# A change to a kernel

A Trainium2 kernel in raw Bass. Each change is traced through the code before it is run; then its result is given, and at the end why.

## The inputs

From the reference program:

~~~python
kernel_name = 'mk_gnn_resnorm_d4_gnn_r32_4c6b42'
~~~

The reference program's inputs, by name, type and shape:

~~~text
x: float32 [3125, 256]
src: int32 [50000]
dst: int32 [50000]
edge_type_3: int32 [50000]
edge_weight: float32 [50000]
L0_gnn_W: float32 [256, 256]
L0_gnn_b: float32 [256]
L0_gnn_mag_w: float32 [1, 256]
L0_gnn_mag_b: float32 [1]
L0_gnn_attn_w: float32 [1, 512]
L1_gnn_Win: float32 [256, 256]
L1_gnn_b_in: float32 [256]
L1_gnn_Wq: float32 [3, 256, 256]
L1_gnn_bq: float32 [3, 256]
L1_gnn_Wk: float32 [3, 256, 256]
L1_gnn_bk: float32 [3, 256]
L1_gnn_Wv: float32 [3, 256, 256]
L1_gnn_bv: float32 [3, 256]
L1_gnn_Eemb: float32 [3, 3, 256]
L1_gnn_Wo: float32 [3, 256, 256]
L1_gnn_bo: float32 [3, 256]
L1_gnn_ln_g: float32 [3, 256]
L1_gnn_ln_b: float32 [3, 256]
L1_gnn_W1: float32 [256, 256]
L1_gnn_b1: float32 [256]
L1_gnn_W2: float32 [256, 256]
L1_gnn_b2: float32 [256]
L2_gnn_W: float32 [256, 256]
L2_gnn_att_src: float32 [8, 32]
L2_gnn_att_dst: float32 [8, 32]
L2_gnn_bias: float32 [256]
L2_gnn_gamma: float32 [256]
L2_gnn_beta: float32 [256]
~~~

## The kernel

This version passes the check below. Parts that the changes do not touch are left out, as marked.

~~~python
from contextlib import ExitStack, contextmanager
import concourse.bass as bass
from concourse import mybir
ALU = mybir.AluOpType
ACT = mybir.ActivationFunctionType
AX = mybir.AxisListType
F32 = mybir.dt.float32
BF16 = mybir.dt.bfloat16
I32 = mybir.dt.int32
P = 128
N, D, E = 3125, 256, 50000
NT = -(-N // P)
NP = NT * P
LASTN = N - (NT - 1) * P
RT = 392
# ... lines 16 to 34 left out
CS = 64
CB = 4
NCB = RT * P // (CS * CB)
# ... lines 38 to 50 left out
def linker(eng, sem):
    count = [0]
    def link(ins):
        count[0] += 1
        ins.then_inc(sem, 1)
        eng.wait_ge(sem, count[0])
    return link
# ... lines 58 to 98 left out
            dve.tensor_copy(K["row"][:, :], K["i_row"][:, :]).then_inc(s["chain"], 1)
# ... lines 100 to 102 left out
def loop_linker(eng, sem, i, per):
    count = [0]
    def link(ins):
        count[0] += 1
        assert count[0] <= per
        ins.then_inc(sem, 1)
        eng.wait_ge(sem, i * per + count[0])
    return link
def sort_prepare(dve, K, B, s):
    W, T, SB, TG, full = B["W"], B["T"], B["SB"], B["TG"], [P, RT]
# ... lines 113 to 116 left out
    link = linker(dve, s["chain"])
# ... lines 118 to 146 left out
        link(dve.scalar_tensor_tensor(out=junk[:, g % 2, :], in0=til[:, 1, :], scalar=tcol[:, g:g + 1],
                                      in1=K["ones"][:, 0:1].broadcast_to([P, SB]), op0=ALU.is_le, op1=ALU.mult,
                                      accum_out=bt[:, g:g + 1]))
# ... lines 150 to 173 left out
    dve.sem_inc(s["placed"], 1)
# ... lines 175 to 187 left out
def scatter(pool, rec, placei, rawrec, sc, top=None):
# ... lines 189 to 200 left out
    for q in range(2):
        pool.wait_ge(sc[q], 128 * ((RT // 8 + 1 - q) // 2))
def sort_tables(nc, K, tag, T, W, rec, oth, kl, trow, pairs, mtab=None, ohtab=None):
    TG, NQ, FULL = -(-T // P), T // QB, T // P
    with ExitStack() as ctx:
        def sb(name, shape, dt=F32):
            return ctx.enter_context(nc.sbuf_tensor(f"{tag}_{name}", shape, dt))
# ... lines 208 to 213 left out
        with phase(nc, tag + "c", "load kl turned cp kb st0 st1 done rowf") as (block, s):
            st = [s["st0"], s["st1"]]
            @block.sync
            def _(sp):
                sp.dma_start(recs[:, :, :].rearrange("p j c -> p (j c)"),
                             rec.rearrange("(p j) c -> p (j c)", p=P)).then_inc(s["load"], 16)
# ... lines 220 to 229 left out
                else:
                    for n in range(W + 1):
# ... lines 232 to 234 left out
                        sp.dma_start(ohtab[n:n + 1, FULL * P * P:T * P].rearrange("a (t e) -> (a t) e", e=P),
                                     ohr[0:T - FULL * P, n % 2, FULL, :]).then_inc(st[n % 2], 16)
# ... lines 237 to 239 left out
            def _(dve):
# ... lines 241 to 257 left out
                dve.tensor_copy(oth[:, :], recs[:, :, 0]).then_inc(s["done"], 1)
# ... lines 259 to 263 left out
                for g in range(TG):
                    w = min(P, T - g * P)
                    dve.wait_ge(s["turned"], g + 1)
# ... lines 267 to 270 left out
                if mtab is not None:
                    for g in range(TG):
                        w = min(P, T - g * P)
                        ins = dve.tensor_tensor(kb[0:w, 0, g, :], kT[0:w, g, :], kT[0:w, g, :], ALU.mult)
                    ins.then_inc(s["kb"], 1)
                else:
                    for n in range(W + 1):
                        if n >= 2:
                            dve.wait_ge(st[n % 2], 32 * (n // 2))
                        dve.tensor_scalar(ohr[:, n % 2, :, :], kT[:, :, :], float(n) if n < W else 0.0, None,
                                          ALU.is_equal if n < W else ALU.is_lt).then_inc(s["kb"], 1)
            @block.tensor
            def _(pe):
                pe.wait_ge(s["kl"], 1)
                for g in range(TG):
                    w = min(P, T - g * P)
                    pe.transpose(ps_k[g][0:w, :], kl[:, g * P:g * P + w], K["ident"][:, :]).then_inc(s["turned"], 1)
def type_counts(nc, K, cnttab):
    NH, W3, NB, full = NP // LO, TYPES * LO, RT // BT, [P, RT]
    with ExitStack() as ctx:
        def sb(name, shape, dt=F32):
            return ctx.enter_context(nc.sbuf_tensor(f"tc_{name}", shape, dt))
# ... lines 293 to 297 left out
        with phase(nc, "tc", "chain hot cnt hist st") as (block, s):
            @block.vector
            def _(dve):
# ... lines 301 to 307 left out
                with dve.Fori(0, NB // 2) as i:
                    for par in range(2):
                        j = i * (2 * BT) + par * BT
                        dve.wait_ge(s["cnt"], i * 2 + par + 1)
                        dve.tensor_tensor(oh_hi[:, par], K["row"][:, 0:NH].unsqueeze(1).broadcast_to([P, BT, NH]),
                                          hi[:, bass.ds(j, BT)].unsqueeze(2).broadcast_to([P, BT, NH]),
                                          ALU.is_equal).then_inc(s["hot"], 1)
                        dve.tensor_tensor(oh_lo[:, par], K["row"][:, 0:W3].unsqueeze(1).broadcast_to([P, BT, W3]),
                                          tlo[:, bass.ds(j, BT)].unsqueeze(2).broadcast_to([P, BT, W3]),
                                          ALU.is_equal).then_inc(s["hot"], 1)
# ... lines 318 to 320 left out
            def _(pe):
                pe.sem_inc(s["cnt"], 2)
                pe.matmul(ps_h[0:NH, 0:W3], K["zero"][:, 0:NH], K["zero"][:, 0:W3], start=True, stop=False,
                          skip_group_check=True)
                with pe.Fori(0, NB // 2) as i:
                    for par in range(2):
                        pe.wait_ge(s["hot"], i * 4 + par * 2 + 2)
# ... lines 328 to 337 left out
def rotation_place(dve, K, B, s):
    rec, none, place, act_f, a, b, c, half_pi, tot, nbi, nbf, placei, batches = (B[n] for n in "rec none place act_f a b c half_pi tot nbi nbf placei batches".split())
    link = linker(dve, s["chain"])
# ... lines 341 to 345 left out
    link(dve.scalar_tensor_tensor(out=b[:, :], in0=a[:, :], scalar=-PI2_A, in1=K["raw_w"][:, :],
                                  op0=ALU.mult, op1=ALU.add))
    link(dve.scalar_tensor_tensor(out=a[:, :], in0=a[:, :], scalar=-PI2_B, in1=b[:, :],
                                  op0=ALU.mult, op1=ALU.add))
    link(dve.tensor_scalar(a[:, :], a[:, :], -TWO_PI / 2, TWO_PI / 2, ALU.max, ALU.min))
    dve.scalar_tensor_tensor(out=c[:, :], in0=a[:, :], scalar=-1.0, in1=a[:, :], op0=ALU.mult,
                             op1=ALU.max).then_inc(s["sin"], 2)
    link(dve.tensor_copy(rec[:, :, 0], K["raw_src"][:, :]))
    link(dve.tensor_copy(rec[:, :, 1], K["raw_dst"][:, :]))
    dve.memset(tot[:, 1:2], 1.0).then_inc(s["pads"], 1)
    dve.wait_ge(s["sins"], 2)
    link(dve.scalar_tensor_tensor(out=rec[:, :, 2], in0=b[:, :], scalar=-2.0, in1=b[:, :],
                                  op0=ALU.mult, op1=ALU.mult))
    link(dve.scalar_tensor_tensor(out=rec[:, :, 3], in0=b[:, :], scalar=2.0, in1=c[:, :],
                                  op0=ALU.mult, op1=ALU.mult))
    link(dve.tensor_tensor(a[:, :], rec[:, :, 0], rec[:, :, 1], ALU.min))
    link(dve.tensor_scalar(act_f[:, :], a[:, :], float(D), None, ALU.is_lt))
    link(dve.memset(b[:, :], 1.0))
    link(dve.tensor_tensor_scan(place[:, :], b[:, :], act_f[:, :], 0.0, ALU.mult, ALU.add))
    dve.tensor_copy(tot[:, 0:1], place[:, RT - 1:RT]).then_inc(s["pads"], 1)
    dve.wait_ge(s["mm"], 1)
    link(dve.tensor_scalar(place[:, :], place[:, :], B["ps_y"][:, 0:1], -1.0 - 2.0 * P * RT, ALU.add, ALU.add))
# ... lines 368 to 375 stand in the diff
    dve.sem_inc(s["nb"], 1)
def rotation_angles(act, K, B, s):
    a, b, c, half_pi = (B[n] for n in "a b c half_pi".split())
    act.wait_ge(s["sin"], 1)
    act.activation(b[:, :], a[:, :], ACT.Sin, scale=0.5).then_inc(s["sins"], 1)
    act.wait_ge(s["sin"], 2)
    act.activation(c[:, :], c[:, :], ACT.Sin, bias=half_pi[:, 0:1], scale=-0.5).then_inc(s["sins"], 1)
def rotation_count(pe, K, B, s):
    tot, ps_y = (B[n] for n in "tot ps_y".split())
    pe.wait_ge(s["pads"], 2)
    pe.matmul(ps_y[:, 0:1], K["later"][:, :], tot[:, 0:1], start=True, stop=True, skip_group_check=True)
    pe.matmul(ps_y[:, 1:2], K["ones"][:, :], tot[:, 0:1], start=True, stop=True,
              skip_group_check=True).then_inc(s["mm"], 1)
def rotation_blank(sp, K, B, s):
# ... lines 390 to 397 stand in the diff
    link = linker(dve, s["chain2"])
    dve.wait_ge(s["iota"], 2)
    link(dve.tensor_scalar(kc[:, 1:2], kc[:, 0:1], CS - 1, None, ALU.bitwise_and))
    for v in range(LV):
        link(dve.tensor_scalar(ki[:, 1, :], ki[:, 0, :], CS - 1, v, ALU.bitwise_and, ALU.logical_shift_right))
        link(dve.tensor_copy(kf[:, :], ki[:, 1, :]))
        link(dve.tensor_scalar(kc[:, 2:3], kc[:, 1:2], v, None, ALU.logical_shift_right))
        link(dve.tensor_scalar(kc[:, 3:4], kc[:, 2:3], 1, None, ALU.bitwise_and))
        link(dve.tensor_copy(kcf[:, 0:2], kc[:, 2:4]))
        link(dve.tensor_scalar(kcf[:, 2:3], kcf[:, 0:1], -1.0, None, ALU.add))
        link(dve.tensor_scalar(mask[:, v, :], kf[:, :], kcf[:, 2:3], kcf[:, 1:2], ALU.is_equal, ALU.mult))
        link(dve.tensor_scalar(kcf[:, 2:3], kcf[:, 0:1], 1.0, None, ALU.add))
        link(dve.tensor_scalar(kcf[:, 3:4], kcf[:, 1:2], -1.0, 1.0, ALU.mult, ALU.add))
        link(dve.tensor_scalar(maskT[:, v, :], kf[:, :], kcf[:, 2:3], kcf[:, 3:4], ALU.is_equal, ALU.mult))
    link(dve.tensor_scalar(rc[:, 0:1], K["col"][:, :], float(CS), None, ALU.is_ge))
    link(dve.tensor_scalar(rc[:, 1:2], rc[:, 0:1], 2.0, -1.0, ALU.mult, ALU.add))
# ... lines 414 to 430 stand in the diff
                                      op0=ALU.mult, op1=ALU.add))
# ... lines 432 to 438 stand in the diff
        link(dve.tensor_tensor(alpha[:, :], w[:, 4, :], C1, ALU.mult))
        link(dve.scalar_tensor_tensor(out=beta[:, :], in0=SN, scalar=rc[:, 1:2], in1=w[:, 4, :],
# ... lines 441 to 564 stand in the diff
            return ctx.enter_context(nc.sbuf_tensor(f"or_{name}", shape, dt))
        def pb(name, shape):
            return ctx.enter_context(nc.psum_tensor(f"or_{name}", shape, F32))
        full, LV = [P, RT], (CS - 1).bit_length()
        B = dict(
            rec=sb("rec", [P, RT, 4]), none=sb("none", [P, RT // 2, 4]), place=sb("rplace", full), placei=sb("rplacei", full, I32),
            act_f=sb("act_f", full), a=sb("a", full), b=sb("b", full), c=sb("c", full), half_pi=sb("half_pi", [P, 1]),
# ... lines 572 to 580 stand in the diff
            ps_y=pb("psy", [P, D]))
        temps = dict(i_t=sb("i_t", full, I32), blk=sb("blk", full), place=sb("place", full), here=sb("here", [P, 3, RT]),
                     run=sb("run", [P, 3, RT]))
        sorts = []
        for i, given in enumerate((by_target, by_source)):
            W, T = given["W"], given["T"]
            SB, TG = NP // W, -(-T // P)
            q = given["tag"]
            sorts.append(dict(
                given, **temps, SB=SB, TG=TG, placei=sb(q + "placei", full, I32), rawrec=sb(q + "rawrec", [P, RT, 2], I32),
                padrec=sb(q + "padrec", [P, T, 2], I32), cnt=sb(q + "cnt", [P, SB]), til=sb(q + "til", [P, 4, SB]),
                til_i=sb(q + "til_i", [P, 2, SB], I32), tcol=sb(q + "tcol", [P, TG]), bt=sb(q + "bt", [P, TG]),
# ... lines 593 to 599 stand in the diff
            names += "".join(f" {given['tag']}_{n}" for n in each.split())
        with phase(nc, "or", names, K["marks"]) as (block, s):
            sems = [{n: s[f"{q['tag']}_{n}"] for n in each.split()} for q in sorts]
            sc = K["marks"]
            @block.gpsimd
            def _(pool):
                ki, kc = B["ki"], B["kc"]
# ... lines 607 to 613 stand in the diff
                for q, t, pair in zip(sorts, sems, (sc[2:4], sc[4:6])):
                    pool.wait_ge(t["padst"], 16)
                    pool.wait_ge(t["placed"], 1)
                    scatter(pool, q["rec"], q["placei"], q["rawrec"], pair)
            @block.sync
            def _(sp):
                rotation_blank(sp, K, B, s)
                for q, t in zip(sorts, sems):
                    sort_store(sp, q, t)
                rotation_fetch(sp, K, B, s)
                for t in sems:
                    sp.wait_ge(t["row"], 16)
# ... lines 626 to 642 left out
def segment_sums(nc, tag, K, H, W, htab, adtab, estab, blocks, quads, ohtab, oth, kl, accT, selftab):
    HC = max(1, H // 4)
    H4 = H // HC
    M = H4 * NBD
    S2 = 2 if H > 1 else 1
    C = S2 * H
# ... lines 649 to 653 left out
    with ExitStack() as ctx:
        def sb(name, shape, dt=F32):
            return ctx.enter_context(nc.sbuf_tensor(f"{tag}_{name}", shape, dt))
        def pb(name, shape):
            return ctx.enter_context(nc.psum_tensor(f"{tag}_{name}", shape, F32))
# ... lines 659 to 667 left out
        own, far = sb("own", [P, H]), sb("far", [P, 2])
        adp = sb("adp", [P, SPLITS, HC, TD], BF16) if S2 > 1 else None
        with ExitStack() as cp:
# ... lines 671 to 676 left out
            with phase(nc, tag + "p", "bt load bto adb esb mm cp btx consts") as (block, s):
# ... lines 678 to 687 left out
                def _(dve):
# ... lines 689 to 692 left out
                    dve.tensor_reduce(sel[:, :], K["ident"][:, :].rearrange("p (h n) -> p n h", n=NBD), AX.X,
                                      ALU.add).then_inc(s["btx"], 1)
                    link(dve.tensor_reduce(quad4[:, :], K["ident"][:, :].rearrange("p (h n) -> p h n", n=NBD), AX.X, ALU.add))
                    dve.wait_ge(s["btx"], 4)
                    dve.tensor_copy(quad[:, :].rearrange("p (h n) -> p h n", n=NBD),
                                    quad4[:, :].unsqueeze(2).broadcast_to([P, 4, NBD])).then_inc(s["btx"], 1)
                    link(dve.tensor_reduce(own[96:128, :], K["ident"][96:128, ROW0:ROW0 + SPLITS * H]
                                           .rearrange("p (s h) -> p h s", h=H), AX.X, ALU.add))
                    link(dve.tensor_scalar(far[:, 0:1], K["ident"][:, PAD:PAD + 1], -FAR, None, ALU.mult))
                    link(dve.tensor_scalar(far[:, 1:2], K["ident"][:, PAD:PAD + 1], FAR, None, ALU.mult))
# ... lines 703 to 713 left out
                    dve.tensor_scalar(bto[:, :], btx[0:DB, 1:1 + TD], K["col"][0:DB, :], None, ALU.is_equal).then_inc(s["bto"], 1)
# ... lines 715 to 735 left out
                def _(act):
                    for c in range(HC if estab is not None else 0):
                        act.wait_ge(s["mm"], HC + c + 1)
                        act.activation(est[0:M, c, :], ps_p[HC + c][0:M, 0:TD], ACT.Copy).then_inc(s["esb"], 1)
        cm = ctx.enter_context(ExitStack())
        sm = lambda name, shape, dt=F32: cm.enter_context(nc.sbuf_tensor(f"{tag}_{name}", shape, dt))
        pm = lambda name, shape: cm.enter_context(nc.psum_tensor(f"{tag}_{name}", shape, F32))
# ... lines 743 to 745 left out
        R = sm("R", [P, 2, GT, C], BF16)
# ... lines 747 to 751 left out
        B = sm("B", [P, 2, SPLITS, S2, HC, GT], BF16)
# ... lines 753 to 762 left out
        ps_y = pm("psy", [P, 3, NBD])
        with ExitStack() as rs:
            rings = [rs.enter_context(nc.semaphore(f"{tag}_ring{r}")) for r in range(RING)]
            names = ("zero clear turn row ctl peak group A adst drop keep spread sel R scale D dc lx dx exd hot E agg take grow "
                     + " ".join(f"oh{r}" for r in range(ROWS)))
            with phase(nc, tag + "m", names, rings) as (block, s):
# ... lines 769 to 797 left out
                def _(act):
# ... lines 799 to 802 left out
                    for st in range(STEPS):
# ... lines 804 to 809 left out
                        if st % PER == 1 and st >= PER + 1 and st // PER - 1 < NG:
# ... lines 811 to 814 left out
                            for lo, hi in ((0, 64), (64, 96)):
                                ins = act.activation(R[lo:hi, g % 2].rearrange("p t (q h) -> p h q t", h=H4),
# ... lines 817 to 841 left out
                def _(pe):
# ... lines 843 to 848 left out
                    for st in range(STEPS):
                        c, b = st - LAG, st - 1
                        if st < NBT:
# ... lines 852 to 854 left out
                            for u in range(4):
                                tr = pe.matmul(ps_t[ROW0:ROW0 + SPLITS * H, u, :], hg[:, st % RING, u, D:W].bitcast(BF16)[:, 0:SPLITS * H],
# ... lines 857 to 876 left out
                        if st % PER == 1 and st >= PER + 1 and st // PER - 1 < NG:
# ... lines 878 to 883 left out
                            for h in range(H4):
                                for n in range(SPLITS):
                                    mm = pe.matmul(ps_x[n * NBD:(n + 1) * NBD, h].rearrange("p s c t -> p (s c t)"),
                                                   K["identb"][0:M, h * NBD:(h + 1) * NBD],
                                                   B[0:M, g % 2, n].rearrange("p s c t -> p (s c t)"), start=True, stop=True,
                                                   skip_group_check=True)
                            mm.then_inc(s["sel"], 1)
                        if 0 <= c - 2 < NBT:
# ... lines 892 to 895 left out
                            for u in range(4):
# ... lines 897 to 902 left out
                                mm = pe.matmul(ps_g[e % 2][0:H, u, 2, :], exd[:, e % 3, u, :],
                                               hot[:, e // PER % 2, (e % PER) * 4 + u, :], start=True, stop=True,
                                               skip_group_check=True)
                            mm.then_inc(s["agg"], 1)
                            if (e + 1) % PER == 0 and (e + 1) // PER < NG:
# ... lines 908 to 911 left out
                                if H > 1:
                                    pe.matmul(ps_y[:, 0:2, :].rearrange("p v n -> p (v n)"), quad[:, :],
                                              spread[:, g % 2].rearrange("p c n -> p (c n)"), start=True, stop=True,
                                              skip_group_check=True)
# ... lines 916 to 984 left out
                                dve.tensor_tensor(hot[:, g % 2], K["row"][:, 0:NBD].unsqueeze(1).broadcast_to([P, GT, NBD]),
                                                  kl[:, g * GT:(g + 1) * GT].unsqueeze(2).broadcast_to([P, GT, NBD]),
                                                  ALU.is_equal).then_inc(s["hot"], 1)
# ... lines 988 to 1088 left out
                            ins = dve.tensor_scalar(lastT[:, q, :], K["row"][0:TQ, 0:DB], bc[:, 0, q:q + 1], bc[:, 2, q:q + 1],
                                                    ALU.is_equal, ALU.mult)
# ... lines 1091 to 1128 left out
def project(nc, tag, K, src, pieces, store=None, extra=None):
# ... lines 1130 to 1142 left out
                act.sem_inc(s["turn"], U)
                act.sem_inc(s["out"], 2)
                act.sem_inc(s["free"], U)
# ... lines 1146 to 1202 left out
                            sp.sem_inc(s["free"], 1)
# ... lines 1204 to 1216 left out
                link(dve.tensor_scalar(co[:, 0:1], K["ident"][:, 0:1], -FAR, None, ALU.mult))
                link(dve.tensor_scalar(co[:, 1:2], K["ident"][:, 1:2], 2.0 * FAR, None, ALU.mult))
                link(dve.tensor_scalar(co[:, 2:3], K["ident"][:, 2:3], -FAR, None, ALU.mult))
# ... lines 1220 to 1227 left out
        def sb(name, shape, dt=F32):
            return ctx.enter_context(nc.sbuf_tensor(f"at_{name}", shape, dt))
# ... lines 1230 to 1272 left out
                def turn(t):
                    if t >= 2:
                        pe.wait_ge(s["xT"], t - 1)
                    for k in range(2):
                        tr = pe.transpose(ps_x[t % 2][:, k, :], Hd[:, t, k * P:(k + 1) * P], K["ident"][:, :])
                    tr.then_inc(s["turn"], 1)
# ... lines 1279 to 1320 left out
def edge_attention(nc, K, kvtab, qtab, mtab, oth, kl, pairs, kv, acc):
    G, R = HEADS1, 4
    HN = G * NBS
    with ExitStack() as ctx:
        def sb(name, shape, dt=F32):
            return ctx.enter_context(nc.sbuf_tensor(f"ea_{name}", shape, dt))
# ... lines 1327 to 1339 left out
        with phase(nc, "ea", names, K["rings"]) as (block, s):
# ... lines 1341 to 1356 left out
                def fetch(b, i, r, later):
                    at = []
                    for v in range(QB // 2):
                        two = sp.value_load(pairs[0:1, bass.ds(b * (QB // 2) + v, 1)], min_val=0, max_val=SB * 256 - 1)
                        at += [(two & 255).with_bounds(min_val=0, max_val=SB - 1),
                               (two >> 8).with_bounds(min_val=0, max_val=SB - 1)]
                    if later:
                        sp.wait_ge(s["score"], b - R + 1)
                    sp.dma_start(mk[0:3, r, :], mtab[:, bass.ds(b * (QB * P), QB * P)]).then_inc(q_s[r], 16)
                    for u in range(QB):
                        sp.dma_start(qb[:, r, u, :], qtab[bass.ds(at[u], 1)].rearrange("a p c -> (a p) c")
                                     ).then_inc(q_s[r], 16)
# ... lines 1369 to 1378 left out
                def turn(b, i, r, later):
                    pe.wait_ge(kv_s[r], i * (16 * QB) + 16 * QB)
                    if later:
                        pe.wait_ge(s["kT"], b)
                    for u in range(QB):
                        for k in range(2):
                            tr = pe.transpose(ps_t[:, u, k, :], kv[:, r, u, k * P:(k + 1) * P], K["ident"][:, :])
                    tr.then_inc(s["turn"], 1)
# ... lines 1387 to 1430 left out
            def _(act):
                def spread(b, i, r, later):
# ... lines 1433 to 1435 left out
                    for k in range(2):
                        ins = act.activation(kT[:, r % 2, 2 * k:2 * k + 2], ps_t[:, 2 * k:2 * k + 2], ACT.Copy)
# ... lines 1438 to 1503 left out
                dve.tensor_tensor(hot[:, :, :], K["row"][:, 0:NBS].unsqueeze(1).broadcast_to([P, TS, NBS]),
                                  kl[:, :].unsqueeze(2).broadcast_to([P, TS, NBS]), ALU.is_equal).then_inc(s["hot"], 1)
# ... lines 1506 to 1515 left out
def attention_update(nc, K, l, H, io, acc, cnttab):
    st = K["st"]
    with ExitStack() as ctx:
        def sb(name, shape, dt=F32):
            return ctx.enter_context(nc.sbuf_tensor(f"au_{name}", shape, dt))
# ... lines 1521 to 1528 left out
        ps_m = [pb(f"psm{i}", [P, D]) for i in range(4)]
        ps_y = pb("psy", [P, D])
        with phase(nc, "au", "load mm ty tys out stat mv eps root rstd z g b relu") as (block, s):
# ... lines 1532 to 1547 left out
            def _(pe):
# ... lines 1549 to 1552 left out
                for t in range(NT):
                    if t >= 4:
                        pe.wait_ge(s["out"], t - 3)
                    nb = P // NBS
# ... lines 1557 to 1701 left out
def dense(nc, tag, K, src, w, b, dst, func):
    with nc.sbuf_tensor(f"{tag}_w", [P, 2, D], F32) as ws, nc.sbuf_tensor(f"{tag}_b", [1, D], F32) as bs:
        load(nc, tag + "l", [(ws[:, :, :], w.rearrange("(k p) n -> p k n", p=P)), (bs[:, :], b.rearrange("(a n) -> a n", a=1))])
        project(nc, tag, K, src, [(lambda k: ws[:, k, :], bs[:, :], D, lambda t, u: dst[:, bass.ds(t, 1), :], func)])
def type_rows(nc, K):
    with nc.psum_tensor("ps_ty", [P, 512], F32) as ps, phase(nc, "ty", "mm cp") as (block, s):
# ... lines 1708 to 1735 left out
def layer2_nodes(nc, K, H, tmp, asrc, adst, selfs, as3, htab, adtab, estab):
    with phase(nc, "l2n", "chain tab st") as (block, s):
# ... lines 1738 to 1749 left out
        def _(sp):
            sp.dma_start(htab[:, 0:D].rearrange("(t p) d -> p t d", p=P), H).then_inc(s["tab"], 16)
            sp.wait_ge(s["chain"], 11)
# ... lines 1753 to 1779 left out
def apply_rotations(nc, K, M, MT, H):
    ps = nc.psum_tensor("ar_ps", [P, 2, D], F32)
    with ps as ps:
        with phase(nc, "ar", "turn cp") as (block, s):
            @block.tensor
            def _(pe):
                for q in range(2):
                    for k in range(2):
                        tr = pe.transpose(ps[:, k, q * P:(q + 1) * P], M[:, q, k * P:(k + 1) * P], K["ident"][:, :])
                tr.then_inc(s["turn"], 1)
            @block.vector
            def _(dve):
                dve.wait_ge(s["turn"], 1)
                dve.tensor_copy(MT[:, :, :], ps[:, :, :]).then_inc(s["cp"], 1)
        project(nc, "pr", K, K["X"], [(lambda k: MT[:, k, :], None, D, lambda t, u: H[:, bass.ds(t, 1), :], ACT.Copy)])
def program(nc, io, out):
    with ExitStack() as ctx:
        ctx.enter_context(nc.allow_non_contiguous_dma(reason="small tables with a few numbers for each node or edge"))
        def sb(name, shape, dt=F32):
            return ctx.enter_context(nc.sbuf_tensor(name, shape, dt))
        def scratch(name, shape, dt=F32):
            return nc.dram_tensor(name, shape, dt, kind="Internal").ap()
        K = dict(
# ... lines 1803 to 1805 left out
            ident=sb("ident", [P, P]), identb=sb("identb", [P, P], BF16), earlier=sb("earlier", [P, P]), ones=sb("ones", [P, P]), zero=sb("zero", [P, D + LO], BF16), later=sb("later", [P, P]),
            col=sb("col", [P, 1]), row=sb("row", [P, 2 * P]),
        )
        rows = lambda w: w.rearrange("(k p) n -> p k n", p=P)
# ... lines 1810 to 1812 left out
        dram = dict(x=io["x"], src=io["src"], dst=io["dst"], typ=io["typ"], w=io["w"])
        oth, kl, pairs = sb("oth", [P, TS], I32), sb("kl", [P, TS]), sb("pairs", [1, TS // 2], I32)
        oth_d, kl_d, quads = sb("oth_d", [P, TD], I32), sb("kl_d", [P, TD]), sb("quads", [1, TD // 4], I32)
        mtab, cnttab = scratch("mtab", (3, TS * P), BF16), scratch("cnttab", (TYPES, NP))
        ohtab, blocks = scratch("ohtab", (NBD + 1, TD * P), BF16), scratch("sd_blocks", (-(-TD // P) * P,), I32)
        K["i_col"], M = sb("i_col", [P, 1], I32), sb("M", [P, 2, D])
        with ExitStack() as cf:
            local = lambda name, shape, dt=F32: cf.enter_context(nc.sbuf_tensor(name, shape, dt))
            for name in ("raw_src", "raw_dst", "raw_typ"):
                K[name] = local(name, [P, RT], I32)
            K["raw_w"] = local("raw_w", [P, RT])
# ... lines 1824 to 1830 stand in the diff
                nc, K, dict(tag="d", key=K["raw_dst"], other=K["raw_src"], W=NBD, T=TD, away=None, rec=recs_d, blocks=blocks,
                            trow=trow_d),
                dict(tag="s", key=K["raw_src"], other=K["raw_dst"], W=NBS, T=TS, away=NP, rec=recs_s,
                     blocks=scratch("sb_blocks", (-(-TS // P) * P,), I32), trow=trow_s), steps, batches, M)
            sort_tables(nc, K, "sd", TD, NBD, recs_d, oth_d, kl_d, trow_d, quads, ohtab=ohtab)
            sort_tables(nc, K, "sb", TS, NBS, recs_s, oth, kl, trow_s, pairs, mtab=mtab)
            type_counts(nc, K, cnttab)
        htab, adtab, estab = scratch("htab", (NP, HROW)), scratch("adtab", (NP, HEADS2)), scratch("estab", (NP, HEADS2))
        selftab, ad0 = scratch("selftab", (NP, HEADS2)), scratch("ad0", (NP, 1))
        with ExitStack() as c0:
            with ExitStack() as cn:
                Hd = cn.enter_context(nc.sbuf_tensor("Hd0", [P, NT, D], F32))
# ... lines 1843 to 1861 left out
            Hd = c0.enter_context(nc.sbuf_tensor("Hd0f", [P, NT, D], F32))
# ... lines 1863 to 1865 left out
        with ExitStack() as c2:
# ... lines 1867 to 1869 left out
            with nc.sbuf_tensor("Hd1", [P, NT, D], F32) as Hd:
# ... lines 1871 to 1873 left out
                with nc.sbuf_tensor("acc1", [P, HEADS1, SB, NBS], F32) as acc1, \
                        nc.sbuf_tensor("kvring", [P, 4, QB, 2 * D], F32) as kv, nc.Fori(0, 3) as l:
# ... lines 1876 to 1878 left out
                with nc.sbuf_tensor("Qb", [P, NT, D], F32) as Qb:
# ... lines 1880 to 1882 left out
                with ExitStack() as cn:
                    node = lambda t, u: Hd[:, bass.ds(t, 1), 0:D]
                    local = lambda name, shape: cn.enter_context(nc.sbuf_tensor(name, shape, F32))
# ... lines 1886 to 1938 left out
~~~

## The check

Each version is built for the chip and then run in the instruction-level simulator with its race detector on. The run must end, and the outputs must be finite and agree with the reference within bounds. A version can fail by a data race, a semaphore race, a deadlock, NaN or inf, wrong values, a read of memory that it has not written, or a refusal by the build. The simulator fills memory that was never written with NaN and refuses most reads of bytes that still belong to an earlier tile.

## Change 1, to the kernel above

~~~diff
--- before.py
+++ after.py
@@ -368,8 +368,8 @@
     link(dve.tensor_tensor(place[:, :], place[:, :], act_f[:, :], ALU.mult))
     link(dve.tensor_scalar(place[:, :], place[:, :], 2.0 * P * RT, None, ALU.add))
     dve.tensor_copy(placei[:, :], place[:, :]).then_inc(s["placed"], 1)
-    link(dve.tensor_scalar(nbi[:, 0:1], B["ps_y"][0:1, 1:2], float(CS * CB - 1), None, ALU.add))
-    link(dve.tensor_scalar(nbi[:, 1:2], nbi[:, 0:1], (CS * CB).bit_length() - 1, None, ALU.logical_shift_right))
+    link(dve.tensor_scalar(nbi[:, 0:1], B["ps_y"][0:1, 1:2], float(2 * CS * CB - 1), None, ALU.add))
+    link(dve.tensor_scalar(nbi[:, 1:2], nbi[:, 0:1], (2 * CS * CB).bit_length() - 1, None, ALU.logical_shift_right))
     link(dve.tensor_copy(nbf[:, 0:1], nbi[:, 1:2]))
     link(dve.tensor_scalar(nbf[:, 1:2], nbf[:, 0:1], 1.0, None, ALU.max))
     link(dve.tensor_copy(batches[:, :], nbf[:, 1:2]))
@@ -390,8 +390,10 @@
     none, c, steps = (B[n] for n in "none c steps".split())
     sp.wait_ge(s["pads"], 1)
     for half in range(2):
-        sp.dma_start(steps.rearrange("(p h j) c -> p h (j c)", p=P, h=2)[:, half, :],
+        sp.dma_start(steps[0:P * RT].rearrange("(p h j) c -> p h (j c)", p=P, h=2)[:, half, :],
                      none[:, :, :].rearrange("p j c -> p (j c)")).then_inc(s["padst"], 16)
+    sp.dma_start(steps[P * RT:P * RT + CS * CB].rearrange("(p j) c -> p (j c)", p=P),
+                 none[:, 0:CS * CB // P, :].rearrange("p j c -> p (j c)")).then_inc(s["padst"], 16)
 def rotation_masks(dve, K, B, s):
     LV = (CS - 1).bit_length()
     ki, kc, kf, kcf, mask, maskT, rc, Y, M = (B[n] for n in "ki kc kf kcf mask maskT rc Y M".split())
@@ -414,17 +416,20 @@
     for q in range(2):
         link(dve.tensor_scalar(Y[:, :], K["row"][:, :], float(-q * P), None, ALU.add))
         link(dve.tensor_scalar(M[:, q, :], Y[:, :], K["col"][:, 0:1], None, ALU.is_equal))
+    link(dve.memset(B["R"][:, :, :, :].rearrange("p c q n -> p (c q n)"), 0.0))
+    link(dve.memset(B["S"][:, :, :].rearrange("p c n -> p (c n)"), 0.0))
+    dve.sem_inc(s["S"], 1)
     dve.sem_inc(s["init"], 1)
 def rotation_vector(dve, K, B, s):
     LV = (CS - 1).bit_length()
-    mask, maskT, rc, rec2, w, own, oth, alpha, beta, la, lb, Lm, Am, Bm, Bx, S, T, Y, ps_r, ps_a, ps_w, ps_y, batches = (B[n] for n in "mask maskT rc rec2 w own oth alpha beta la lb Lm Am Bm Bx S T Y ps_r ps_a ps_w ps_y batches".split())
-    dve.sem_inc(s["free"], 1)
-    n = dve.value_load(batches[0:1, 0:1], min_val=1, max_val=NCB)
-    NPAR = 9
-    NCH = NPAR + 4 * CB + 6
-    with dve.Fori(0, n) as i:
-        link = loop_linker(dve, s["chain3"], i, NCH)
-        dve.wait_ge(s["rec"], i * 32 + 32)
+    NTT, NCH = 1 + 2 * (LV - 1), 9 + 2 * CB + 1 + 2 * CB + 1 + 2 + 1 + 1
+    mask, maskT, rc, rec2, w, own, oth, alpha, beta, la, lb = (B[n] for n in
+                                                               "mask maskT rc rec2 w own oth alpha beta la lb".split())
+    Lm, Am, Bm, Bx, S, T, R, Y, ps_r, ps_a, ps_w, ps_y, batches = (B[n] for n in
+                                                                   "Lm Am Bm Bx S T R Y ps_r ps_a ps_w ps_y batches".split())
+    eye = K["ident"][:, :].unsqueeze(1).broadcast_to([P, CB, P])
+    def parameters(link, b, h):
+        dve.wait_ge(s["rec"], b * 32 + 32)
         I, J, C1, SN = (rec2[:, :, q] for q in range(4))
         link(dve.tensor_tensor(w[:, 0, :], J, I, ALU.subtract))
         link(dve.scalar_tensor_tensor(out=w[:, 1, :], in0=w[:, 0, :], scalar=rc[:, 0:1], in1=I,
@@ -432,7 +437,7 @@
         link(dve.scalar_tensor_tensor(out=w[:, 2, :], in0=w[:, 0, :], scalar=rc[:, 0:1], in1=J,
                                       op0=ALU.mult, op1=ALU.subtract))
         link(dve.tensor_scalar(oth[:, :], w[:, 2, :], -1.0, float(D - 1), ALU.mult, ALU.min))
-        link(dve.tensor_scalar(own[:, :], w[:, 1, :], float(D - 1), None, ALU.min))
+        link(dve.tensor_scalar(own[:, h, :], w[:, 1, :], float(D - 1), None, ALU.min))
         link(dve.tensor_scalar(w[:, 3, :], w[:, 0, :], 0.0, rc[:, 0:1], ALU.not_equal, ALU.max))
         link(dve.scalar_tensor_tensor(out=w[:, 4, :], in0=w[:, 1, :], scalar=float(D), in1=w[:, 3, :],
                                       op0=ALU.is_lt, op1=ALU.mult))
@@ -441,124 +446,188 @@
                                       op0=ALU.mult, op1=ALU.mult))
         dve.sem_inc(s["free"], 1)
         dve.sem_inc(s["par"], 1)
+    def rights(link, h):
         for c in range(CB):
-            link(dve.tensor_scalar(Bm[:, c, :], K["row"][:, :], own[:, c:c + 1], alpha[:, c:c + 1],
+            link(dve.tensor_scalar(Bm[:, h, c, :], K["row"][:, :], own[:, h, c:c + 1], alpha[:, c:c + 1],
                                    ALU.is_equal, ALU.mult))
             link(dve.tensor_scalar(Bx[:, c, :], K["row"][:, :], oth[:, c:c + 1], beta[:, c:c + 1],
                                    ALU.is_equal, ALU.mult))
-        link(dve.tensor_tensor(Bm[:, :, :], Bm[:, :, :], Bx[:, :, :], ALU.add))
-        dve.wait_ge(s["row"], i + 1)
-        link(dve.tensor_tensor(S[:, :, :], K["row"][:, :].unsqueeze(1).broadcast_to([P, CB, D]),
-                               own[:, :].unsqueeze(2).broadcast_to([P, CB, D]), ALU.is_equal))
+        link(dve.tensor_tensor(Bm[:, h], Bm[:, h], Bx[:, :, :], ALU.add))
+    def lefts(link, b, h):
+        dve.wait_ge(s["row"], b + 1)
         for c in range(CB):
-            link(dve.tensor_scalar(la[:, c, :], ps_r[:, c, :], own[:, c:c + 1], alpha[:, c:c + 1],
+            link(dve.tensor_scalar(la[:, c, :], ps_r[:, c, :], own[:, h, c:c + 1], alpha[:, c:c + 1],
                                    ALU.is_equal, ALU.mult))
             link(dve.tensor_scalar(lb[:, c, :], ps_r[:, c, :], oth[:, c:c + 1], beta[:, c:c + 1],
                                    ALU.is_equal, ALU.mult))
         link(dve.tensor_tensor(la[:, :, :], la[:, :, :], lb[:, :, :], ALU.add))
         dve.sem_inc(s["l"], 1)
+    def levels(link, h):
         for c in range(CB):
-            ins = dve.tensor_tensor(Lm[:, c], la[:, c, :].unsqueeze(1).broadcast_to([P, LV, P]),
-                                    mask[:, :, :], ALU.mult)
+            ins = dve.tensor_tensor(Lm[:, h, c], la[:, c, :].unsqueeze(1).broadcast_to([P, LV, P]), mask[:, :, :], ALU.mult)
         link(ins)
-        dve.wait_ge(s["turn"], i + 1)
+    def turned(link, b, h):
+        dve.wait_ge(s["turn"], b + 1)
         for c in range(CB):
-            ins = dve.tensor_tensor(Am[:, c], ps_a[:, c, :].unsqueeze(1).broadcast_to([P, LV, P]),
-                                    maskT[:, :, :], ALU.mult)
+            ins = dve.tensor_tensor(Am[:, h, c], ps_a[:, c, :].unsqueeze(1).broadcast_to([P, LV, P]), maskT[:, :, :], ALU.mult)
         link(ins)
-        eye = K["ident"][:, :].unsqueeze(1).broadcast_to([P, CB, P])
-        link(dve.tensor_tensor(T[:, :, 0, :], Lm[:, :, 0, :], eye, ALU.add))
-        dve.tensor_tensor(T[:, :, 1, :], Am[:, :, 0, :], eye, ALU.add).then_inc(s["tt"], 1)
-        for v in range(1, LV):
-            dve.wait_ge(s["w"], i * (LV - 1) + v)
-            dve.wait_ge(s["tt"], i * (1 + 2 * (LV - 1)) + 1 + 2 * (v - 1))
-            for q in range(2):
-                dve.tensor_tensor(T[:, 2 * q:2 * q + 2], ps_w[q][:, :, :, :], T[:, 2 * q:2 * q + 2],
-                                  ALU.add).then_inc(s["tt"], 1)
-        for c in range(CB):
-            dve.wait_ge(s["y"], i * CB + c + 1)
-            dve.tensor_copy(Y[:, :], ps_y[:, :]).then_inc(s["ys"], 1)
+    def copied(k, c):
+        dve.wait_ge(s["y"], k * CB + c + 1)
+        dve.tensor_copy(Y[:, :], ps_y[:, :]).then_inc(s["ys"], 1)
+    dve.sem_inc(s["free"], 1)
+    n = dve.value_load(batches[0:1, 0:1], min_val=1, max_val=NCB // 2)
+    link = linker(dve, s["chain4"])
+    parameters(link, 0, 0)
+    rights(link, 0)
+    lefts(link, 0, 0)
+    levels(link, 0)
+    turned(link, 0, 0)
+    with dve.Fori(0, n) as i:
+        for h in range(2):
+            b = i * 2 + h
+            link = loop_linker(dve, s["chain3"], b, NCH)
+            dve.wait_ge(s["r"], b + 1)
+            link(dve.tensor_tensor(T[:, :, 0, :], Lm[:, h, :, 0, :], eye, ALU.add))
+            dve.tensor_tensor(T[:, :, 1, :], Am[:, h, :, 0, :], eye, ALU.add).then_inc(s["tt"], 1)
+            for v in range(1, LV):
+                if v <= CB:
+                    copied(b, v - 1)
+                if v == 1:
+                    parameters(link, b + 1, 1 - h)
+                if v == 2:
+                    rights(link, 1 - h)
+                if v == 3:
+                    lefts(link, b + 1, 1 - h)
+                if v == 4:
+                    levels(link, 1 - h)
+                dve.wait_ge(s["w"], b * (LV - 1) + v)
+                dve.wait_ge(s["tt"], b * NTT + 1 + 2 * (v - 1))
+                for q in range(2):
+                    dve.tensor_tensor(T[:, 2 * q:2 * q + 2], ps_w[q][:, :, :, :], T[:, 2 * q:2 * q + 2],
+                                      ALU.add).then_inc(s["tt"], 1)
+            turned(link, b + 1, 1 - h)
+            dve.wait_ge(s["m"], b * CB + CB)
+            dve.tensor_tensor(S[:, :, :], K["row"][:, :].unsqueeze(1).broadcast_to([P, CB, D]),
+                              own[:, h, :].unsqueeze(2).broadcast_to([P, CB, D]), ALU.is_equal).then_inc(s["S"], 1)
+    for c in range(CB):
+        copied(n * 2, c)
 def rotation_tensor(pe, K, B, s):
     LV = (CS - 1).bit_length()
-    own, la, Lm, Am, Bm, S, T, V, R, Y, ps_m, ps_r, ps_a, ps_v, ps_w, ps_y, M, batches = (B[n] for n in "own la Lm Am Bm S T V R Y ps_m ps_r ps_a ps_v ps_w ps_y M batches".split())
+    NTT = 1 + 2 * (LV - 1)
+    own, la, Lm, Am, Bm, S, T, V, R, Y = (B[n] for n in "own la Lm Am Bm S T V R Y".split())
+    ps_m, ps_r, ps_a, ps_v, ps_w, ps_y, M, batches = (B[n] for n in "ps_m ps_r ps_a ps_v ps_w ps_y M batches".split())
+    def rows(b, h):
+        pe.wait_ge(s["par"], b + 1)
+        for c in range(CB):
+            mm = pe.matmul(ps_r[:, c, :], own[:, h, c:c + 1].broadcast_to([P, P]), K["ident"][:, :],
+                           start=True, stop=True, skip_group_check=True)
+        mm.then_inc(s["row"], 1)
+    def turn(b):
+        pe.wait_ge(s["l"], b + 1)
+        for c in range(CB):
+            tr = pe.transpose(ps_a[:, c, :], la[:, c, :], K["ident"][:, :])
+        tr.then_inc(s["turn"], 1)
+    def ahead(k, c):
+        if c == 0:
+            pe.wait_ge(s["rs"], k + 1)
+        pe.wait_ge(s["ms"], k * CB + c + 1)
+        for q in range(2):
+            mm = pe.matmul(ps_y[:, :], R[:, c, q, :], M[:, q, :], start=(q == 0), stop=(q == 1))
+        mm.then_inc(s["y"], 1)
+    def applied(k, c):
+        if c == 0:
+            pe.wait_ge(s["S"], k + 1)
+        pe.wait_ge(s["ys"], k * CB + c + 1)
+        for q in range(2):
+            mm = pe.matmul(ps_m[:, q, :], S[:, c, q * P:(q + 1) * P], Y[:, :], start=False, stop=True,
+                           skip_group_check=True)
+        mm.then_inc(s["m"], 1)
     pe.wait_ge(s["nb"], 1)
-    n = pe.value_load(batches[0:1, 0:1], min_val=1, max_val=NCB)
+    n = pe.value_load(batches[0:1, 0:1], min_val=1, max_val=NCB // 2)
     pe.wait_ge(s["init"], 1)
     both = M[:, :, :].rearrange("p q n -> p (q n)")
     pe.matmul(ps_m[:, :, :].rearrange("p q n -> p (q n)"), K["ident"][:, :], both, start=True, stop=True,
               skip_group_check=True)
-    NTT = 1 + 2 * (LV - 1)
+    pe.sem_inc(s["r"], 1)
+    rows(0, 0)
+    turn(0)
     with pe.Fori(0, n) as i:
-        pe.wait_ge(s["par"], i + 1)
-        for c in range(CB):
-            mm = pe.matmul(ps_r[:, c, :], own[:, c:c + 1].broadcast_to([P, P]), K["ident"][:, :],
-                           start=True, stop=True, skip_group_check=True)
-        mm.then_inc(s["row"], 1)
-        pe.wait_ge(s["l"], i + 1)
-        for c in range(CB):
-            tr = pe.transpose(ps_a[:, c, :], la[:, c, :], K["ident"][:, :])
-        tr.then_inc(s["turn"], 1)
-        for v in range(1, LV):
-            pe.wait_ge(s["tt"], i * NTT + 1 + 2 * (v - 1))
+        for h in range(2):
+            b = i * 2 + h
+            for v in range(1, LV):
+                pe.wait_ge(s["tt"], b * NTT + 1 + 2 * (v - 1))
+                if v == 1:
+                    pe.wait_ge(s["rs"], b + 1)
+                for c in range(CB):
+                    pe.matmul(ps_v[c // 2][:, c % 2, 0, :], Am[:, h, c, v, :], T[:, c, 0, :], start=True, stop=True,
+                              skip_group_check=True)
+                    mm = pe.matmul(ps_v[c // 2][:, c % 2, 1, :], Lm[:, h, c, v, :], T[:, c, 1, :], start=True,
+                                   stop=True, skip_group_check=True)
+                mm.then_inc(s["v"], 1)
+                if v <= CB:
+                    ahead(b, v - 1)
+                if v == 2:
+                    rows(b + 1, 1 - h)
+                if v == 4:
+                    turn(b + 1)
+                pe.wait_ge(s["vs"], b * (LV - 1) + v)
+                for c in range(CB):
+                    pe.matmul(ps_w[c // 2][:, c % 2, 0, :], T[:, c, 1, :], V[:, c, 0, :], start=True, stop=True,
+                              skip_group_check=True)
+                    mm = pe.matmul(ps_w[c // 2][:, c % 2, 1, :], T[:, c, 0, :], V[:, c, 1, :], start=True,
+                                   stop=True, skip_group_check=True)
+                mm.then_inc(s["w"], 1)
+                if v <= CB:
+                    applied(b, v - 1)
+            pe.wait_ge(s["tt"], b * NTT + NTT)
             for c in range(CB):
-                pe.matmul(ps_v[c // 2][:, c % 2, 0, :], Am[:, c, v, :], T[:, c, 0, :], start=True, stop=True,
-                          skip_group_check=True)
-                mm = pe.matmul(ps_v[c // 2][:, c % 2, 1, :], Lm[:, c, v, :], T[:, c, 1, :], start=True,
-                               stop=True, skip_group_check=True)
-            mm.then_inc(s["v"], 1)
-            pe.wait_ge(s["vs"], i * (LV - 1) + v)
-            for c in range(CB):
-                pe.matmul(ps_w[c // 2][:, c % 2, 0, :], T[:, c, 1, :], V[:, c, 0, :], start=True, stop=True,
-                          skip_group_check=True)
-                mm = pe.matmul(ps_w[c // 2][:, c % 2, 1, :], T[:, c, 0, :], V[:, c, 1, :], start=True,
-                               stop=True, skip_group_check=True)
-            mm.then_inc(s["w"], 1)
-        pe.wait_ge(s["tt"], i * NTT + NTT)
-        for c in range(CB):
-            for q in range(2):
-                mm = pe.matmul(ps_v[c // 2][:, c % 2, q, :], Bm[:, c, q * P:(q + 1) * P], T[:, c, 1, :],
-                               start=True, stop=True, skip_group_check=True)
-        mm.then_inc(s["r"], 1)
-        pe.wait_ge(s["rs"], i + 1)
-        for c in range(CB):
-            pe.wait_ge(s["ms"], i * CB + c + 1)
-            for q in range(2):
-                mm = pe.matmul(ps_y[:, :], R[:, c, q, :], M[:, q, :], start=(q == 0), stop=(q == 1))
-            mm.then_inc(s["y"], 1)
-            pe.wait_ge(s["ys"], i * CB + c + 1)
-            for q in range(2):
-                mm = pe.matmul(ps_m[:, q, :], S[:, c, q * P:(q + 1) * P], Y[:, :], start=False, stop=True,
-                               skip_group_check=True)
-            mm.then_inc(s["m"], 1)
+                for q in range(2):
+                    mm = pe.matmul(ps_v[c // 2][:, c % 2, q, :], Bm[:, h, c, q * P:(q + 1) * P], T[:, c, 1, :],
+                                   start=True, stop=True, skip_group_check=True)
+            mm.then_inc(s["r"], 1)
+    for c in range(CB):
+        ahead(n * 2, c)
+        applied(n * 2, c)
 def rotation_scalar(act, K, B, s):
     LV = (CS - 1).bit_length()
     V, R, ps_m, ps_v, M, batches = (B[n] for n in "V R ps_m ps_v M batches".split())
+    def kept(k, c):
+        act.wait_ge(s["m"], k * CB + c + 1)
+        act.activation(M[:, :, :], ps_m[:, :, :], ACT.Copy).then_inc(s["ms"], 1)
     act.wait_ge(s["nb"], 1)
-    n = act.value_load(batches[0:1, 0:1], min_val=1, max_val=NCB)
+    n = act.value_load(batches[0:1, 0:1], min_val=1, max_val=NCB // 2)
+    act.sem_inc(s["rs"], 1)
     with act.Fori(0, n) as i:
-        for v in range(1, LV):
-            act.wait_ge(s["v"], i * (LV - 1) + v)
+        for h in range(2):
+            b = i * 2 + h
+            for v in range(1, LV):
+                act.wait_ge(s["v"], b * (LV - 1) + v)
+                for q in range(2):
+                    ins = act.activation(V[:, 2 * q:2 * q + 2], ps_v[q][:, :, :, :], ACT.Copy)
+                ins.then_inc(s["vs"], 1)
+                if v <= CB:
+                    kept(b, v - 1)
+            act.wait_ge(s["r"], b + 2)
             for q in range(2):
-                ins = act.activation(V[:, 2 * q:2 * q + 2], ps_v[q][:, :, :, :], ACT.Copy)
-            ins.then_inc(s["vs"], 1)
-        act.wait_ge(s["r"], i + 1)
-        for q in range(2):
-            ins = act.activation(R[:, 2 * q:2 * q + 2], ps_v[q][:, :, :, :], ACT.Copy)
-        ins.then_inc(s["rs"], 1)
-        for c in range(CB):
-            act.wait_ge(s["m"], i * CB + c + 1)
-            act.activation(M[:, :, :], ps_m[:, :, :], ACT.Copy).then_inc(s["ms"], 1)
+                ins = act.activation(R[:, 2 * q:2 * q + 2], ps_v[q][:, :, :, :], ACT.Copy)
+            ins.then_inc(s["rs"], 1)
+    for c in range(CB):
+        kept(n * 2, c)
 def rotation_fetch(sp, K, B, s):
     rec2, batches, steps = (B[n] for n in "rec2 batches steps".split())
-    sp.wait_ge(s["nb"], 1)
-    n = sp.value_load(batches[0:1, 0:1], min_val=1, max_val=NCB)
-    sp.wait_ge(s["listed"], 1)
-    with sp.Fori(0, n) as i:
-        sp.wait_ge(s["free"], i + 1)
+    def fetch(b):
+        sp.wait_ge(s["free"], b + 1)
         for r in range(2):
             sp.dma_start(rec2[r * CS:(r + 1) * CS, :, :],
-                         steps[bass.ds(i * (CS * CB), CS * CB), :].rearrange("(c k) f -> k c f", k=CS)
+                         steps[bass.ds(b * (CS * CB), CS * CB), :].rearrange("(c k) f -> k c f", k=CS)
                          ).then_inc(s["rec"], 16)
+    sp.wait_ge(s["nb"], 1)
+    n = sp.value_load(batches[0:1, 0:1], min_val=1, max_val=NCB // 2)
+    sp.wait_ge(s["listed"], 1)
+    fetch(0)
+    with sp.Fori(0, n) as i:
+        for h in range(2):
+            fetch(i * 2 + h + 1)
 def order_and_rotate(nc, K, by_target, by_source, steps, batches, M):
     with ExitStack() as ctx:
         def sb(name, shape, dt=F32):
@@ -572,9 +641,9 @@
             tot=sb("tot", [P, 2]), nbi=sb("nbi", [1, 2], I32), nbf=sb("nbf", [1, 2]), batches=batches, steps=steps, M=M,
             ki=sb("ki", [P, 2, P], I32), kc=sb("kc", [P, 4], I32), kf=sb("kf", [P, P]), kcf=sb("kcf", [P, 4]),
             mask=sb("mask", [P, LV, P]), maskT=sb("maskT", [P, LV, P]), rc=sb("rc", [P, 2]), rec2=sb("rec2", [P, CB, 4]),
-            w=sb("w", [P, 6, CB]), own=sb("own", [P, CB]), oth=sb("oth", [P, CB]), alpha=sb("alpha", [P, CB]),
-            beta=sb("beta", [P, CB]), la=sb("la", [P, CB, P]), lb=sb("lb", [P, CB, P]), Lm=sb("Lm", [P, CB, LV, P]),
-            Am=sb("Am", [P, CB, LV, P]), Bm=sb("Bm", [P, CB, D]), Bx=sb("Bx", [P, CB, D]), S=sb("S", [P, CB, D]),
+            w=sb("w", [P, 6, CB]), own=sb("own", [P, 2, CB]), oth=sb("oth", [P, CB]), alpha=sb("alpha", [P, CB]),
+            beta=sb("beta", [P, CB]), la=sb("la", [P, CB, P]), lb=sb("lb", [P, CB, P]), Lm=sb("Lm", [P, 2, CB, LV, P]),
+            Am=sb("Am", [P, 2, CB, LV, P]), Bm=sb("Bm", [P, 2, CB, D]), Bx=sb("Bx", [P, CB, D]), S=sb("S", [P, CB, D]),
             T=sb("T", [P, CB, 2, P]), V=sb("V", [P, CB, 2, P]), R=sb("R", [P, CB, 2, P]), Y=sb("Y", [P, D]),
             ps_m=pb("psm", [P, 2, D]), ps_r=pb("psr", [P, CB, P]), ps_a=pb("psa", [P, CB, P]),
             ps_v=[pb(f"psv{i}", [P, 2, 2, P]) for i in range(2)], ps_w=[pb(f"psw{i}", [P, 2, 2, P]) for i in range(2)],
@@ -593,7 +662,7 @@
                 bti=sb(q + "bti", [P, TG], I32), junk=sb(q + "junk", [P, 2, SB]),
                 ps_o=B["ps_v"][i][:, :, :, :].rearrange("p a b c -> p (a b c)"),
                 ps_n=B["ps_w"][i][:, :, :, :].rearrange("p a b c -> p (a b c)")))
-        names = "chain chain2 chain3 sin sins mm pads padst placed nb init listed iota"
+        names = "chain chain2 chain3 chain4 S sin sins mm pads padst placed nb init listed iota"
         names += " rec free par row l turn v vs w tt r rs y ys m ms"
         each = "chain cnt offs pads padst here run put tiles tilest placed row"
         for given in (by_target, by_source):
@@ -607,7 +676,7 @@
                 pool.iota(ki[:, 0, :], pattern=[[1, P]], base=0, channel_multiplier=0).then_inc(s["iota"], 1)
                 pool.iota(kc[:, 0:1], pattern=[[0, 1]], base=0, channel_multiplier=1).then_inc(s["iota"], 1)
                 pool.sem_inc(s["ms"], 1)
-                pool.wait_ge(s["padst"], 32)
+                pool.wait_ge(s["padst"], 48)
                 pool.wait_ge(s["placed"], 1)
                 scatter(pool, steps, B["placei"], B["rec"], sc[0:2], P * RT - 1)
                 pool.sem_inc(s["listed"], 1)
@@ -1824,7 +1893,7 @@
             with nc.sbuf_tensor("i_row", [P, 2 * P], I32) as K["i_row"]:
                 constants(nc, K, dram)
                 mask_rows(nc, K)
-            batches, steps = local("batches", [1, 1], I32), scratch("steps", (RT * P, 4))
+            batches, steps = local("batches", [1, 1], I32), scratch("steps", (RT * P + CS * CB, 4))
             recs_d, recs_s = scratch("sd_rec", (TD * P, 2), I32), scratch("sb_rec", (TS * P, 2), I32)
             trow_d, trow_s = local("trow_d", [1, TD], I32), local("trow_s", [1, TS], I32)
             order_and_rotate(
~~~

### Trace

1. The diff in order.
- `rotation_place`: the batch count is now `ceil(total / 512)`, through `nbi`, `nbf` and `batches`.
- `rotation_blank`: the two blank stores are confined to `steps[0:P*RT]`. A third store covers the 256-row tail, for +16 on `padst`.
- `rotation_masks`: zero memsets of `R` and `S`, then `sem_inc` of `S`.
- `rotation_vector`: split into helpers, with a prologue on `chain4` and a loop over `h` on `chain3`. `own`, `Bm`, `Lm` and `Am` are indexed by `h`. `NCH` is rewritten and the `S` mask moves to the end of the batch.
- `rotation_tensor`, `rotation_scalar`: the R-by-M products run one batch late, and `r` and `rs` are seeded with 1.
- `rotation_fetch`: fetch 0, then b+1 for each b.
- Allocations, semaphore names, the wait `padst` 48 and the `steps` shape change to match.

2. Blank rows. `steps` has 392*128 + 256 = 50432 rows. The main stores write 50176 rows, and the tail store covers 50176 to 50431 as 2 rows per partition from `none[:, 0:2, :]`. Pool waits for 48 = 3*16, the full total, before the scatter. The last fetch is b = 2n at row 512n. With total 50000, n = 98 and the fetch covers 50176 to 50431, exactly the tail. `NCB // 2` = 196 // 2 = 98 agrees with the bound.

3. Batch count arithmetic. `2*CS*CB` = 512 and `(512).bit_length() - 1` = 9, so the shift divides by 512. The later maximum with 1.0 makes n at least 1, so both h = 0 and h = 1 are always executed.

4. Is the first use of `R` and `S` covered? The memsets are linked on `chain2` before `sem_inc(s["S"], 1)` and `sem_inc(s["init"], 1)`. PE waits `init` before any matmul of `rotation_tensor`, and `applied(0, 0)` waits `S` >= 1. The delayed first product therefore reads zeros.

5. Fetch handshake. DVE seeds `free` to 1 and fetch(0) passes. `parameters(0)` waits `rec` 32, then raises `free` to 2 after its links, and fetch(1) passes. `parameters(link, 1, 1)` waits `rec` 64. Only two DMAs for one batch are in flight, and their full total is waited for, so a mixed count cannot satisfy it.

6. Prologue on `ps_r`, `ps_a` and `own`. `par` 1 lets PE run rows(0, 0) and `row` reaches 1. lefts(0, 0) waits 1 and raises `l` to 1; turn(0) raises `turn` to 1; turned(0, 0) consumes it. `chain4` has its own linear linker, so its total does not enter `chain3`. PE seeds `r` to 1 and DVE enters b = 0.

7. Trip b = 0, with `LV` = 6 and v from 1 to 5. DVE's first T add is linked and the second raises `tt` to 1. PE waits `tt` 1 and `rs` 1, which ACT's seed gives, and raises `v`. PE then does ahead(0, 0): `rs` 1, `ms` 1 from Pool's seed, `y` = 1. DVE copied(0, 0) waits `y` 1 and raises `ys`. PE waits `vs` 1 and issues the `ps_w` products, then applied(0, 0). No cycle exists here: DVE does parameters(1) and then waits `w` 1, which PE reaches without rows(1).

8. Remaining b = 0 stages. At v = 2 PE issues rows(1, 1) after `par` 2; at v = 3 DVE's lefts waits `row` 2. At v = 4 PE's turn(1) waits `l` 2, already raised. DVE's turned(1, 1) waits `turn` 2. `ps_r` is overwritten only after `par` 2, which follows lefts(0)'s linked reads. `ps_a` is overwritten only after `l` 2, which follows turned(0)'s linked reads. The `S` rewrite waits `m` >= 4, so all four readers are finished.

9. `ps_v`, `R` and `Y` hazards. The closing products raise `r` to 2 and ACT waits b + 2 = 2. Next-batch writes of `ps_v` wait `rs` 2. ACT overwrites `R` only after `r` 2, which follows the ahead(0) matmuls; matmuls complete in program order, as the Trainium skill states in its TensorE matmul page. `copied` needs a new `y`, issued after the previous `applied`, which closes the `Y` reuse.

10. Does the `chain3` stride equal the links made in one batch? `loop_linker` waits `i * per + count[0]`, so each trip must add exactly `per`. With CB = 4, `NCH` = 9 + 8 + 1 + 8 + 1 + 2 + 1 + 1 = 31. Links made in one trip:
- T level 0: 1.
- `parameters`: `w0`, `w1`, `w2`, `oth`, `own`, `w3`, `w4`, `alpha`, `beta` = 9.
- `rights`: 8 + 1 = 9.
- `lefts`: 8 + 1 = 9.
- `levels`: 1.
- `turned`: 1.

The sum is 30.

11. Against the old constant: 9 + 4*4 + 6 = 31. The old trip linked 9 parameters, 16 masks, and the `Bm` add, `S`, the `la` add, `Lm`, `Am` and T level 0, which is six more, so 31 was exact. The new `S` write uses `.then_inc(s["S"], 1)` in place of `link`, so one link left while the constant stayed at 31.

12. Running the counter. After b = 0, `chain3` = 30. The assertion `count[0] <= per` checks only the upper side: 30 <= 31 passes. At b = 1, the first `link` wraps the T level 0 add: `chain3` becomes 31 and DVE waits for 1*31 + 1 = 32. No printed line on another engine increments `chain3`, and DVE issues nothing past that wait. PE then waits for b = 1's first `tt` (0-based 11 + 1 = 12) at 11, and ACT waits for its next `v`. SP's next fetch waits on `free`, which DVE no longer raises.

13. Space. `Lm` and `Am` grow by 12288 bytes each and `Bm` by 4096 per partition, with `own` adding 16: 28688 bytes. The full total depends on omitted allocations and cannot be formed. The printed rotation buffers come to about 107 KiB and the sort temporaries to about 14 KiB, which shows no refusal against about 208 KiB. The PSUM tensors are unchanged. The new memsets are fp32 on SBUF, and the T, `Lm` and `Am` operands keep their engines and memory kinds.

14. Forecast. The first batch is ordered by its semaphores. The second batch's first linked wait asks for 32 when only 31 can arrive, on every schedule and for every n because n is at least 1. The run is expected to stop there. A build refusal over space is the only competing earlier outcome, and nothing printed establishes it.

Verdict before the run: it deadlocks (chance of passing: 2 in 100).

### Result

The version deadlocked.

~~~text
DeadlockException: Deadlock detected!
simulate(): machine quiescent with 8 timeline(s) still parked — deadlock:
  Core 0: DVE waits for an instruction of its own.
  The program has branches, so an instruction said to be still to come may never run.
  Core 0: DVE is stuck at I-7211 (TensorTensor, kernel.py:491): or_chain3 (Sem120) is 31 and must be >= 32. DVE I-6999 (TensorTensor, kernel.py:490) adds 1 on each pass of its loop, and DVE is stuck in that loop at I-7211; 59 more instructions would add to it.
  Core 0: ACT is stuck at I-7513 (Activation, kernel.py:606): or_v (Sem139) is 5 and must be >= 6. PE I-7636 (Matmult, kernel.py:564) adds 1 on each pass of its loop, and PE is stuck in that loop at I-7802; 9 more instructions would add to it.
  Core 0: SP is stuck at I-55845 (FusedRegOps, just before kernel.py:621): or_free (Sem134) is 3 and must be >= 4. DVE I-7053 (EventSemaphore, just after kernel.py:445) adds 1 on each pass of its loop, and DVE is stuck in that loop at I-7211; 1 more instruction would add to it.
  Core 0: PL is stuck at I-8027 (EventSemaphore): barrier_Pool_Activation_PE_DVE_SP_gather (Sem96) is 0 and must be >= 4. DVE I-8022 (Drain, just before kernel.py:243) would add 1, but comes 111 instructions after I-7211, where DVE is stuck; 131 more instructions would add to it.
  Core 0: PE is stuck at I-7802 (EventSemaphore, just before kernel.py:562): or_tt (Sem142) is 11 and must be >= 12.
~~~

## Trying a fix

Steps 10 to 12 found this fault: `or_chain3` is 31 and must be >= 32 because `NCH` is 31 while one batch makes 30 links. ACT at `or_v` 5, PE at `or_tt` 11 and SP at `or_free` 3 are stuck behind DVE.

~~~diff
--- before.py
+++ after.py
@@ -423,5 +423,5 @@
 def rotation_vector(dve, K, B, s):
     LV = (CS - 1).bit_length()
-    NTT, NCH = 1 + 2 * (LV - 1), 9 + 2 * CB + 1 + 2 * CB + 1 + 2 + 1 + 1
+    NTT, NCH = 1 + 2 * (LV - 1), 9 + 2 * CB + 1 + 2 * CB + 1 + 2 + 1
     mask, maskT, rc, rec2, w, own, oth, alpha, beta, la, lb = (B[n] for n in
                                                                "mask maskT rc rec2 w own oth alpha beta la lb".split())
~~~

`NCH` becomes 9 + 8 + 1 + 8 + 1 + 2 + 1 = 30, which equals the links of a batch, so batch 1 waits for 31 and the assertion still holds. The build already succeeded, so space is settled. The remaining risk is a race or wrong values in later batches or the final `copied` and `applied`, which the stop hid. Their printed waits balance, so it weighs little. Chance of passing: 91 in 100.

The patched version passed the check.

The run confirms that 30 is the stride, and the later batches and the closing `copied` and `applied` calls passed the check as well; the patched version was not run on a chip. The patch cures the fault and gives up no overlap and no part of the change. Turning the `S` write back into a link would also bring the count to 31, but that write would then no longer raise `s["S"]` unless a `sem_inc` followed it.

## Why change 1 failed

`loop_linker` makes each link wait for `i * per + count[0]`, so `per` must equal the links made in one pass. The code fixes this rule; its assert catches only a count that is too large. Before the change the `S` mask was itself a link, and the constant was exact.

A chip would hang too: by the code, nothing else raises that semaphore and the second batch of a loop trip (h = 1) always runs.

The trace in hindsight. Steps 10 to 12 decided it, and they hold. Step 13 rested on left-out allocations; the program was built and simulated, which settles its space doubt. The patched version differs from the failing one in the `NCH` line alone and passed, so the handshakes traced in steps 4 to 9 raised nothing under the check.

To carry over. When work in a loop moves from a linked instruction to another semaphore, recount the links made per pass and compare them with the stride in the wait; an assert with `<=` does not notice a stride one too large.
